# A change to a kernel

A Trainium2 kernel in raw Bass. Each change is traced through the code before it is run; then its result is given, and at the end why.

## The inputs

From the reference program:

~~~python
kernel_name = 'mk_audio_tower_d1_tok_aud1d256_r4_f6013a'
~~~

The reference program's inputs, by name, type and shape:

~~~text
x: float32 [16, 4000]
L0_attn_Wq: float32 [64, 512]
L0_attn_Wk: float32 [64, 512]
L0_attn_Wv: float32 [64, 512]
L0_attn_Wo: float32 [512, 64]
L0_ffn_sW1: float32 [64, 64]
L0_ffn_sb1: float32 [64]
L0_ffn_sW2: float32 [64, 128]
L0_ffn_sb2: float32 [128]
L0_ffn_sW3: float32 [128, 64]
L0_ffn_sb3: float32 [64]
L0_ffn_eW1: float32 [4, 64, 128]
L0_ffn_eb1: float32 [4, 128]
L0_ffn_eW2: float32 [4, 128, 64]
L0_ffn_eb2: float32 [4, 64]
L0_ffn_eW3: float32 [4, 64, 64]
L0_ffn_eb3: float32 [4, 64]
L0_ffn_gW: float32 [64, 4]
L0_ffn_gb: float32 [4]
~~~

## The kernel

This version passes the check below. Parts that the changes do not touch are left out, as marked.

~~~python
from contextlib import ExitStack
import numpy as np
import concourse.bass as bass
from concourse import mybir
ALU = mybir.AluOpType
ACT = mybir.ActivationFunctionType
F32 = mybir.dt.float32
F16 = mybir.dt.float16
I32 = mybir.dt.int32
AX_X = mybir.AxisListType.X
NB, NS = 16, 4000
UP, WIN = 4, 64
HOP = WIN // UP
NW = (UP * (NS - 1) + 1 - WIN) // WIN + 1
P = (NW + 1) // 2
TAP = 2 * HOP + 3
TAPS, TAPS0 = 36, 64
NBIN = WIN // 2 + 1
F, H, E = WIN, 8, 4
R = F // 2
NG = NB // 2
TB = 2 * P
TG = 2 * TB
QSCALE = 64.0
SCORE_SCALE = float(F) ** 0.5 / QSCALE
ALPHA, BETA = 0.12, 0.9
PARTS = ((0, 0, 2), (1, 0, 3), (0, 1, 4), (1, 1, 5), (2, None, 6), (3, None, 6))
EPS = 1e-5
STAGE = 512
OUT_BANK = (NG - 1) * (6,) + (7,)
def columns(sizes):
    at, out = 0, {}
    for name, n in sizes:
        out[name] = (at, at + n)
        at += n
    return out, at
CF, NCF = columns([("interp", 128), ("dft", 128), ("fold4", 128), ("minus_low", 1)])
CH, NCH = columns([("ident", 128), ("spread", 4 * 128)])
WA, NWA = columns([("q", H * F), ("k", H * F), ("v", H * F), ("o", H * F)])
WF, NWF = columns([("w1", E * 128 + F), ("gate", E), ("w2", E * F), ("w2s", 128), ("w3", 3 * F),
                   ("b1", E + 1), ("b2", 3), ("gb", E), ("b3", 2 * F)])
NV = 4 * E + 2
KV = 72
TAP_COLS = (slice(0, 4 * P), slice(4 * P, 8 * P), slice(8 * P, NB * P))
# ... lines 45 to 81 left out
def build(nc, x, cf_in, ch_in, wa_in, wf_in, out, y_dram):
    with ExitStack() as ctx:
        def sb(name, shape, dt=F32):
            return ctx.enter_context(nc.sbuf_tensor(name, shape, dt))
        def sem(name):
            return ctx.enter_context(nc.semaphore(name))
# ... lines 88 to 90 left out
        wf = sb("wf", [128, NWF])
# ... lines 92 to 96 left out
        H1 = area[:, 0:E * TG].rearrange("p (e n) -> p e n", e=E)
        H1s = area[:, E * TG:E * TG + 2 * TB].rearrange("p (s n) -> p s n", s=2)
        H2 = area[:, 2 * (E + 1) * TG:2 * (E + 4) * TG].rearrange("p (s k n) -> p s k n", s=2, k=3)
        square7 = sb("square7", [128, NB * P])
        mag = sb("mag", [P, NB * 2, NBIN + 1])
# ... lines 102 to 116 left out
        XT = sb("XT", [128, 3, TG], F16)
        YP = sb("YP", [128, 2, 2, 2, TG], F16)
        YS = sb("YS", [128, 3, H, TG], F16)
        H1p = YS[:].rearrange("p a h n -> p (a h n)")[:, 0:4 * E * TG].rearrange("p (s v e n) -> p s v e n", s=2, v=2, e=E)
        probs = sb("probs", [P, 3, 4, TB])
        ZS = sb("ZS", [128, 2, 2, TG])
# ... lines 123 to 127 left out
        x2s = sb("x2s", [P, 2, 4, 2 * F], F16)
        X2T = sb("X2T", [128, NG, TG], F16)
        w1h = sb("w1h", [128, E * 128 + F + E], F16)
        w1l = sb("w1l", [128, E * 128 + F + E], F16)
# ... lines 132 to 138 left out
        WT = sb("WT", [KV, NB, P], F16)
        H2r = sb("H2r", [128, 2, 2, TG])
        res = sb("res", [P, 2, 2, 2, F])
        ps = ctx.enter_context(nc.psum_tensor("ps", [128, 8, 512], F32))
        def half_bank(n, rows, tiles):
            return ps[0:rows, n, :].bitcast(F16)[:, 0:tiles * 128].rearrange("p (t n) -> p t n", t=tiles)
        ident16 = ch[:, slice(*CH["ident"])]
        interp_in, const_in, const16_in, attn_w_in, ffn_w_in = (
            sem(s) for s in ("interp_in", "const_in", "const16_in", "attn_w_in", "ffn_w_in"))
        taps_in = [sem(f"taps_in{q}") for q in range(3)]
        w16_set = sem("w16_set")
        warm_set, idle_set, pad_set, pad_pool, interp_mm, gsq_done, gauss_done, poly_done, sum_done = (
            sem(s) for s in ("warm_set", "idle_set", "pad_set", "pad_pool", "interp_mm", "gsq_done", "gauss_done", "poly_done", "sum_done"))
        dft_mm, sq_done, act1, dve1 = (sem(s) for s in ("dft_mm", "sq_done", "act1", "dve1"))
        wfold_mm, vfold_mm, wq_cp, wk_cp, wv_cp, wprod_mm, wprod_hi, wprod_lo, wout_mm, wout_cp = (
            sem(s) for s in ("wfold_mm", "vfold_mm", "wq_cp", "wk_cp", "wv_cp", "wprod_mm", "wprod_hi", "wprod_lo",
                             "wout_mm", "wout_cp"))
        xn_pool = sem("xn_pool")
        xs0_done, xs_pool, half_set, square_pool, centre_pool, token_pool, rstd_done = (
            sem(s) for s in ("xs0_done", "xs_pool", "half_set", "square_pool", "centre_pool", "token_pool", "rstd_done"))
        xt_mm, xt_cp, y_mm, y_hi, y_lo = (sem(s) for s in ("xt_mm", "xt_cp", "y_mm", "y_hi", "y_lo"))
        y_part_out = [[[sem(f"y_part_out{g}_{k}_{hl}") for hl in range(2)] for k in range(2)] for g in range(2)]
        y_out = [[sem(f"y_out{i}_{k}") for k in range(2)] for i in range(2)]
        y_in = [[sem(f"y_in{i}_{k}") for k in range(2)] for i in range(3)]
        yd_mm, yd_hi, yd_lo = (sem(s) for s in ("yd_mm", "yd_hi", "yd_lo"))
        s_mm, s_act, z_mm, z_cp = (sem(s) for s in ("s_mm", "s_act", "z_mm", "z_cp"))
        ao_mm, h2_done = (sem(s) for s in ("ao_mm", "h2_done"))
        mirrored, packed = sem("mirrored"), sem("packed")
        ln_dve, ln_pool, x2s_done, x2t_mm, x2t_cp = (sem(s) for s in ("ln_dve", "ln_pool", "x2s_done", "x2t_mm", "x2t_cp"))
        w1_split, w2_split, gate_mm, gate_dve, gate_act, b3_hi = (
            sem(s) for s in ("w1_split", "w2_split", "gate_mm", "gate_dve", "gate_act", "b3_hi"))
        route_done, wt_mm, wt_cp = (sem(s) for s in ("route_done", "wt_mm", "wt_cp"))
        l1_mm, l1_act, l1_dve, h1_hi, h1_lo, l2_mm, l2_act = (sem(s) for s in ("l1_mm", "l1_act", "l1_dve", "h1_hi", "h1_lo", "l2_mm", "l2_act"))
        wb_mm, mix_done, l3_mm, res_done = (
            sem(s) for s in ("wb_mm", "mix_done", "l3_mm", "res_done"))
        out_done = [sem("out_done0"), sem("out_done1")]
        block = ctx.enter_context(nc.Block())
        first, others, third, later = slice(0, 8), slice(8, 2 * NB), slice(8, 16), slice(16, 2 * NB)
        second, rest = slice(8, 16), slice(16, 2 * NB)
        def columns_of(b):
            return slice(0, TG) if b is None else slice(b * TB, (b + 1) * TB)
        unit_of = [(bb, half) for half in range(2) for bb in range(2)]
        def x_bank(g):
            return {0: 1, 2: 6}.get(g, 7)
        def y_bank(g, k):
            return 7 if g == 1 or (g, k) == (2, 1) else 6
        def stage_read(eng, g, k):
            eng.wait_ge(y_in[g % 3][k], sum(32 if n < 3 else 64 for n in range(g % 3, g + 1, 3) if n))
        @block.sync
        def _(sp):
            for i, cols in enumerate(TAP_COLS):
                if i == 1:
                    sp.wait_ge(pad_set, 2)
                elif i == 2:
                    sp.wait_ge(pad_pool, 1)
                rows = TAPS if i else TAPS0
                sp.dma_start(tapsT[0:rows, cols], x[0:rows, cols]).then_inc(taps_in[i], 16)
            sp.wait_ge(taps_in[2], 16)
            sp.dma_start(wa[:], wa_in).then_inc(attn_w_in, 16)
            sp.dma_start(ch[:], ch_in).then_inc(const16_in, 16)
            sp.dma_start(wf[:], wf_in).then_inc(ffn_w_in, 16)
            def send(g, k):
                if g < 3:
                    for hl, ready in enumerate((y_hi, y_lo)):
                        sp.wait_ge(ready, 2 * g + k - 1)
                        sp.dma_start(y_dram[g - 1][hl, k], YP[:, g % 2, hl, k, :]).then_inc(y_part_out[g - 1][k][hl], 16)
                    return
                sp.wait_ge(y_lo, 2 * g + k - 1)
                sp.dma_start(y_dram[g - 1][:, k, :, 0:TG].rearrange("h p n -> p h n"),
                             YP[:, g % 2, :, k, :]).then_inc(y_out[g % 2][k], 16)
            def read_back(g, k):
                if g < 3:
                    for hl in range(2):
                        sp.wait_ge(y_part_out[g - 1][k][hl], 16)
                        stage = y_dram[g - 1][hl, k]
                        src = bass.AP(stage.tensor, stage.offset, [[4 * TG, R], [0, 2], [1, 4 * TG]])
                        sp.dma_start(YS[F * hl:F * hl + F, g % 3, 4 * k:4 * k + 4, :].rearrange("p m n -> p (m n)"),
                                     src).then_inc(y_in[g % 3][k], 16)
                    return
                sp.wait_ge(y_out[g % 2][k], 16 * ((g - 1) // 2))
                sp.wait_ge(s_mm, 8 * (g - 3) + 4 * (k + 1))
                for hl in range(2):
                    stage = y_dram[g - 1][hl, k]
                    for copy in range(2):
                        src = bass.AP(stage.tensor, stage.offset, [[4 * STAGE, R], [STAGE, 4], [1, TG]])
                        sp.dma_start(YS[F * hl + copy:F * hl + F:2, g % 3, 4 * k:4 * k + 4, :], src).then_inc(y_in[g % 3][k], 16)
            send(1, 0)
# ... lines 226 to 246 left out
        def _(pe):
            mm = nc.tensor.matmul
            def keep_warm(count):
                for _ in range(count):
                    mm(ps[:, 0, :].rearrange("p (a n) -> p a n", a=4), warm[:],
                       warm[:].unsqueeze(1).broadcast_to([128, 4, 128]), start=True, stop=True)
            pe.wait_ge(warm_set, 1)
            keep_warm(6)
            pe.wait_ge(interp_in, 16)
            pe.wait_ge(pad_set, 1)
            for q in range(4):
                if q < 3:
                    pe.wait_ge(taps_in[q], 16)
                mm(ps[:, 4 + q, 0:4 * P], cf[:, slice(*CF["interp"])], tapsT[:, 4 * q * P:4 * (q + 1) * P],
                   start=True, stop=True).then_inc(interp_mm, 1)
            pe.wait_ge(const_in, 16)
            for q in range(4):
# ... lines 264 to 324 left out
            def y_project(g, k):
# ... lines 326 to 334 left out
                for i in range(4):
                    last = mm(ps[R * i:R * i + R, y_bank(g, k), 0:TG], scoreP[:, k, 8 * i:8 * i + 8, :].rearrange("p f m -> p (f m)"), XT[:, g % 3, :],
                              start=True, stop=True)
                last.then_inc(y_mm, 1)
            def y_part(i):
                p, b, bank = PARTS[i]
                cols = columns_of(b)
                if i == 0:
                    pe.wait_ge(xt_cp, 1)
                    pe.wait_ge(wprod_lo, 1)
                    pe.wait_ge(wout_cp, 1)
                if i == 5:
                    pe.wait_ge(yd_lo, 5)
                slot = 4 * (p % 2) + 2 * (p // 2)
                mm(ps[:, bank, cols], scoreW[:, slot:slot + 2].rearrange("p h f r -> p (h f r)"), XT[:, 0, cols],
                   start=True, stop=True).then_inc(yd_mm, 1)
            def scores(n):
                g, t = divmod(n, 8)
# ... lines 353 to 357 left out
                if g == 0:
                    key = (2 * bb + cj) * P
                    for i in range(2):
                        pair = 2 * half + i
                        pe.wait_ge(yd_lo, (5 if half else 3 if bb else 1) + i)
                        for hl in range(2):
                            for j in range(2):
                                last = mm(ps[0:P, 2 * (n % 2) + j, i * TB:(i + 1) * TB],
                                          XT[F * j:F * j + F, 0, key:key + P],
                                          YS[F * j:F * j + F, 0, 2 * pair + hl, bb * TB:(bb + 1) * TB],
                                          start=(hl == 0), stop=(hl == 1))
                    last.then_inc(s_mm, 1)
                    return
                for j in range(2):
                    for c in range(4):
                        k0, k1 = R * c, min(R * c + R, P)
                        last = mm(ps[k0:k1, 2 * (n % 2) + j, 0:TG].rearrange("p (h n) -> p h n", h=2),
                                  XT[:, g % 3, (2 * bb + cj) * P + k0:(2 * bb + cj) * P + k1],
                                  YS[:, g % 3, 4 * half + 2 * j:4 * half + 2 * j + 2, bb * TB:(bb + 1) * TB],
                                  start=True, stop=True)
                last.then_inc(s_mm, 1)
            def mix(n):
                g, t = divmod(n, 8)
# ... lines 381 to 388 left out
                for hh in range(4):
                    last = mm(ps[R * hh:R * hh + R, 4 + bb, half * TB:(half + 1) * TB],
                              xn[0:keys, 4 * g + 2 * bb + cj, :], probs[0:keys, n % 3, hh, :],
                              start=(cj == 0), stop=(cj == 1))
                last.then_inc(z_mm, 1)
            def attn_out(g):
                pe.wait_ge(z_cp, 4 * g + 4)
                for t in range(4):
                    for half in range(2):
                        for c in range(4):
                            q0, q1 = R * c, min(R * c + R, P)
                            last = mm(ps[q0:q1, 7, t * F:(t + 1) * F], ZS[:, g % 2, half, t * P + q0:t * P + q1],
                                      outW[:, half, :], start=(half == 0), stop=(half == 1))
                last.then_inc(ao_mm, 1)
            def x2_transpose(g):
                pe.wait_ge(x2s_done, g + 1)
                pe.wait_ge(h2_done, min(g + 2, NG))
                if g == NG - 1:
                    pe.wait_ge(x2t_cp, g)
                xt = half_bank(7, 128, 4)
                for i in range(4):
                    for c in range(4):
                        last = nc.tensor.transpose(xt[R * c:R * c + R, i, 0:P], x2s[:, g % 2, i, R * c:R * c + R],
                                                   ident16[0:P, 0:P])
                last.then_inc(x2t_mm, 1)
            def gates(r):
                bank = 6 + r
                if r == 0:
                    pe.wait_ge(w1_split, 5)
                    pe.wait_ge(y_lo, 2 * NG - 2)
                pe.wait_ge(x2t_cp, 4 * r + 4)
                for i in range(NB):
                    row = NB * r + i
                    last = mm(ps[0:P, bank, 2 * i * E:2 * (i + 1) * E],
                              X2T[:, row // 4, (row % 4) * P:(row % 4 + 1) * P],
                              wg[:].rearrange("p k e -> p (k e)"), start=True, stop=True)
                last.then_inc(gate_mm, 1)
            def routing_T(r):
                pe.wait_ge(route_done, r + 1)
                pe.wait_ge(w16_set, 1)
                wt = half_bank(6 + r, KV, 8)
                for b in range(8):
                    last = nc.tensor.transpose(wt[:, b, 0:P], w16[:, 8 * r + b, :], ident16[0:P, 0:P])
                last.then_inc(wt_mm, 1)
            x_transpose(0)
            for i in range(4):
                y_part(i)
            x_transpose(1)
            for n in range(8 * NG):
# ... lines 438 to 449 left out
                if n in (5, 6):
                    y_project(2, n - 5)
                if t == (2 if g == 1 else 1) and 1 <= g < NG - 2:
                    x_transpose(g + 2)
                if t == (3 if g == 1 else 2) and 1 <= g < NG - 2:
                    y_project(g + 2, 0)
                if t == (5 if g == 1 else 4) and 1 <= g < NG - 2:
                    y_project(g + 2, 1)
                if t == (6 if g == 1 else 3) and g >= 1:
                    if g + 2 < NG:
                        pe.wait_ge(xt_cp, g + 3)
                    else:
                        pe.wait_ge(x2t_cp, g - 2)
                    attn_out(g - 1)
                if t == 7 and g >= 2:
                    x2_transpose(g - 2)
                if n == 8 * (NG - 2) + 1:
                    gates(0)
            for n in (8 * NG - 2, 8 * NG - 1):
                mix(n)
            def layer1(g, e):
                n = (E + 1) * g + e
                if n >= 3:
                    pg, pu = divmod(n - 3, E + 1)
                    if pu < E:
                        pe.wait_ge(l1_act, E * pg + pu + 1)
                    else:
                        pe.wait_ge(l1_dve, pg + 1)
                for k, w in enumerate((w1h, w1l)):
                    for c in range(2):
                        if e < E:
                            last = mm(ps[F * c:F * c + F, n % 3, 0:TG], w[:, e * 128 + F * c:e * 128 + F * c + F],
                                      X2T[:, g, :], start=(k == 0), stop=(k == 1))
                        else:
                            last = mm(ps[F * c:F * c + F, n % 3, 0:TB].rearrange("p (b n) -> p b n", b=2),
                                      w[:, E * 128:E * 128 + F],
                                      X2T[:, g, :].rearrange("p (b c n) -> p b c n", b=2, c=2)[:, :, c, :],
                                      start=(k == 0), stop=(k == 1))
                last.then_inc(l1_mm, 1)
            def layer2(g, k):
                if g >= 1 and k == 0:
                    pe.wait_ge(l2_act, 3 * g)
                if k < 2:
                    if g == 0 and k == 0:
                        pe.wait_ge(w2_split, 2)
                    pe.wait_ge(h1_lo, E * g + 2 * k + 2)
                    for i, (w, h) in enumerate(((0, 0), (1, 0), (0, 1))):
                        for j in range(2):
                            e = 2 * k + j
                            last = mm(ps[F * j:F * j + F, 3 + k, 0:TG], w2p[:, w, e * F:(e + 1) * F],
                                      H1p[:, g % 2, h, e, :], start=(i == 0), stop=(i == 2))
                else:
                    pe.wait_ge(l2_act, 3 * g + 2)
                    pe.wait_ge(l1_dve, g + 1)
                    for m in range(2):
                        for c in range(2):
                            at = WF["w2s"][0] + F * m
                            last = mm(ps[F * m:F * m + F, 3 + c, 0:TB], wf[F * c:F * c + F, at:at + F],
                                      H1s[F * c:F * c + F, g % 2, :], start=True, stop=True)
                last.then_inc(l2_mm, 1)
            def spread(g, k):
                m = 2 * g + k
                if g % 4 == 0 and k == 0:
                    pe.wait_ge(wt_cp, g // 4 + 1)
                if m >= 1:
                    pe.wait_ge(mix_done, m)
                for c in range(2):
                    for e in range(2):
                        at = CH["spread"][0] + (2 * k + c) * 128 + F * e
                        o = ps[F * e:F * e + F, 5, 0:TG].rearrange("p (b c n) -> p b c n", b=2, c=2)[:, :, c, :]
                        last = mm(o, ch[0:KV, at:at + F], WT[:, 2 * g:2 * g + 2, :], start=True, stop=True)
                last.then_inc(wb_mm, 1)
            def layer3(g):
                pe.wait_ge(mix_done, 2 * g + 2)
                pe.wait_ge(l2_act, 3 * g + 3)
                if 1 <= g < NG - 1:
                    pe.wait_ge(res_done, g)
                for t in range(4):
                    b, c = divmod(t, 2)
                    for q0, q1 in ((0, F), (F, P)):
                        mm(ps[q0:q1, OUT_BANK[g], t * F:(t + 1) * F], WT[:, 2 * g + b, q0:q1], b3s[:, c * F:(c + 1) * F],
                           start=True, stop=False)
                    for k in range(3):
                        for q0, q1 in ((0, F), (F, P)):
                            last = mm(ps[q0:q1, OUT_BANK[g], t * F:(t + 1) * F],
                                      H2[:, g % 2, k, t * P + q0:t * P + q1],
                                      wf[:, WF["w3"][0] + k * F:WF["w3"][0] + (k + 1) * F],
                                      start=False, stop=(k == 2))
                last.then_inc(l3_mm, 1)
            pe.wait_ge(w1_split, 5)
            pe.wait_ge(s_act, 8 * NG)
# ... lines 541 to 582 left out
        def parts(rows):
            return xs[:, rows, :, 0], xs[:, rows, :, 1], xn[:, rows, :]
        dve1_at = {}
        gate_at = {}
        class Steps:
            def __init__(self, eng, s):
                self.eng, self.s, self.n = eng, s, 0
            def done(self, ins):
                ins.then_inc(self.s, 1)
                self.n += 1
                return self.n
            def wait(self, n=None):
                self.eng.wait_ge(self.s, self.n if n is None else n)
        @block.vector
        def _(dve):
# ... lines 598 to 610 left out
            def wide(row, rows, n, of):
                return of[:, row, rows].unsqueeze(2).broadcast_to([P, rows.stop - rows.start, n])
            def peaks(rows):
                return mag[:, rows, NBIN:NBIN + 1].broadcast_to([P, rows.stop - rows.start, NBIN])
            def power(rows, q):
                dve.wait_ge(sq_done, q)
                dve1_at["power", rows.start] = st.done(
                    v.tensor_tensor(spec2[:, rows, 1:NBIN - 1], spec2[:, rows, 1:NBIN - 1],
                                    spec2[:, rows, NBIN:F], ALU.add))
            def over(rows):
                dve1_at["over", rows.start] = st.done(
                    v.scalar_tensor_tensor(masked[:, rows, :], peaks(rows), -ALPHA, mag[:, rows, 0:NBIN],
                                           ALU.mult, ALU.add))
            def distance(rows):
                st.wait(st.done(v.tensor_tensor(masked[:, rows, :], masked[:, rows, :], mag[:, rows, 0:NBIN], ALU.mult)))
                dve1_at["dist", rows.start] = st.done(
                    v.scalar_tensor_tensor(dist[:, rows, :], peaks(rows), -BETA, masked[:, rows, :],
                                           ALU.mult, ALU.add))
# ... lines 629 to 645 left out
            def soft_minimum(rows):
                st.wait()
                dve1_at["token", rows.start] = st.done(
                    v.tensor_tensor(tok[:, rows, 0:NBIN], masked[:, rows, :], dist[:, rows, :], ALU.subtract))
            def total(rows, of, plus=0.0):
                st.wait()
                if plus:
                    st.done(v.scalar_tensor_tensor(norm[:, 1, rows], of[:, rows, 0], -plus, of[:, rows, R],
                                                   ALU.add, ALU.add))
                else:
                    st.done(v.tensor_tensor(norm[:, 1, rows], of[:, rows, 0], of[:, rows, R], ALU.add))
                st.wait(st.done(v.tensor_reduce(norm[:, 0, rows], of[:, rows, 0:NBIN], AX_X, ALU.add)))
                st.done(v.scalar_tensor_tensor(norm[:, 2, rows], norm[:, 0, rows], 2.0, norm[:, 1, rows],
                                               ALU.mult, ALU.subtract))
            def centre(rows):
                st.wait()
                dve1_at["centred", rows.start] = st.done(
                    v.scalar_tensor_tensor(mag[:, rows, 0:NBIN], wide(2, rows, NBIN, norm), -1.0 / F,
                                           tok[:, rows, 0:NBIN], ALU.mult, ALU.add))
            def square(rows):
                st.wait()
                st.done(v.tensor_tensor(masked[:, rows, :], mag[:, rows, 0:NBIN], mag[:, rows, 0:NBIN], ALU.mult))
            def variance(rows):
                st.wait()
                dve1_at["variance", rows.start] = st.done(
                    v.tensor_scalar(norm[:, 3, rows], norm[:, 2, rows], 1.0 / F, EPS, ALU.mult, ALU.add))
# ... lines 672 to 691 left out
            def x_take(g):
                dve.wait_ge(xt_mm, g + 1)
                if g >= 3:
                    dve.wait_ge(s_mm, 8 * (g - 2))
                v.tensor_copy(XT[:, g % 3, :].rearrange("p (t n) -> p t n", t=4),
                              half_bank(x_bank(g), 128, 4)[:, :, 0:P]).then_inc(xt_cp, 1)
            def y_cast(g, k):
                m = 2 * g + k - 2
                dve.wait_ge(y_mm, m + 1)
                if g in (3, 4):
                    dve.wait_ge(y_part_out[g - 3][k][0], 16)
                if g >= 5:
                    dve.wait_ge(y_out[g % 2][k], 16 * ((g - 3) // 2))
                v.tensor_copy(YP[:, g % 2, 0, k, :], ps[:, y_bank(g, k), 0:TG]).then_inc(y_hi, 1)
            def y_rest(g, k):
                m = 2 * g + k - 2
                dve.wait_ge(y_hi, m + 1)
                if g in (3, 4):
                    dve.wait_ge(y_part_out[g - 3][k][1], 16)
                v.tensor_tensor(YP[:, g % 2, 1, k, :], ps[:, y_bank(g, k), 0:TG], YP[:, g % 2, 0, k, :],
                                ALU.subtract).then_inc(y_lo, 1)
            def y_take(g, k):
                y_cast(g, k)
                y_rest(g, k)
            def z_take(g, u):
                bb, half = unit_of[u]
                dve.wait_ge(z_mm, 8 * g + 2 * u + 2)
                if g >= 2:
                    dve.wait_ge(ao_mm, g - 1)
                v.tensor_copy(ZS[:, g % 2, half, bb * TB:(bb + 1) * TB],
                              ps[:, 4 + bb, half * TB:(half + 1) * TB]).then_inc(z_cp, 1)
            def add_attention(g):
                rows = slice(4 * g, 4 * g + 4)
                dve.wait_ge(ao_mm, g + 1)
                dve.wait_ge(mirrored, 2)
                v.scalar_tensor_tensor(h2[:, rows, :], ps[0:P, 7, 0:4 * F].rearrange("p (t f) -> p t f", f=F), 0.0,
                                       tok[:, rows, :], ALU.max, ALU.add).then_inc(h2_done, 1)
            def centre2(g):
                rows = slice(4 * g, 4 * g + 4)
                dve.wait_ge(h2_done, g + 1)
                v.tensor_reduce(lnst[:, 0, :], h2[:, rows, :], AX_X, ALU.add).then_inc(ln_dve, 1)
                dve.wait_ge(ln_dve, 3 * g + 1)
                if g >= 1:
                    dve.wait_ge(x2s_done, g)
                v.scalar_tensor_tensor(ln[:], lnst[:, 0, :].unsqueeze(2).broadcast_to([P, 4, F]), -1.0 / F,
                                       h2[:, rows, :], ALU.mult, ALU.add).then_inc(ln_dve, 1)
            def squares2(g):
                dve.wait_ge(ln_pool, 5 * g + 1)
                v.tensor_reduce(lnst[:, 2, :], lnsq[:], AX_X, ALU.add).then_inc(ln_dve, 1)
            def x2_take(g):
                dve.wait_ge(x2t_mm, g + 1)
                v.tensor_copy(X2T[:, g, :].rearrange("p (t n) -> p t n", t=4),
                              half_bank(7, 128, 4)[:, :, 0:P]).then_inc(x2t_cp, 1)
            gst = Steps(dve, gate_dve)
            def step(ins):
                gst.wait(gst.done(ins))
            def per_token(row):
                return gs[:, row].unsqueeze(2).broadcast_to([P, NB, E])
            def gate_logits(r):
                if r:
                    dve.wait_ge(wt_mm, r)
                dve.wait_ge(gate_mm, r + 1)
                gb = wf[0:P, slice(*WF["gb"])].unsqueeze(1).broadcast_to([P, NB, E])
                step(v.tensor_reduce(gt[:, 0], ps[0:P, 6 + r, 0:2 * NB * E].rearrange("p (t k e) -> p t e k", k=2, e=E),
                                     AX_X, ALU.add))
                step(v.tensor_tensor(gt[:, 0], gt[:, 0], gb, ALU.add))
                step(v.tensor_reduce(gs[:, 0], gt[:, 0], AX_X, ALU.max))
                gst.done(v.tensor_tensor(gt[:, 0], gt[:, 0], per_token(0), ALU.subtract))
                gate_at["logits", r] = gst.n
            def gate_softmax(r):
                dve.wait_ge(gate_act, 4 * r + 2)
                step(v.reciprocal(gt[:, 2], gt[:, 2]))
                step(v.tensor_tensor(gt[:, 1], gt[:, 1], gt[:, 2], ALU.mult))
                gst.done(v.tensor_reduce(gs[:, 1], gt[:, 1], AX_X, ALU.add))
            def gate_scale(r):
                gst.wait()
                step(v.reciprocal(gs[:, 2], gs[:, 1]))
                gst.done(v.tensor_tensor(gt[:, 1], gt[:, 1], per_token(2), ALU.mult))
            def count_wins(d):
                gst.wait()
                gst.done(v.tensor_tensor(gt[:, 0, :, 0:E - d], gt[:, 0, :, 0:E - d], gt[:, 1 + d, :, 0:E - d], ALU.add))
                gst.wait()
                gst.done(v.tensor_tensor(gt[:, 0, :, d:E], gt[:, 0, :, d:E], gt[:, 1 + d, :, 0:E - d], ALU.subtract))
            def gate_wins_near(r):
                gst.wait()
                for e in range(E):
                    gst.done(v.memset(gt[:, 0, :, e], float(e)))
                for d in range(1, E):
                    gst.done(v.tensor_tensor(gt[:, 1 + d, :, 0:E - d], gt[:, 1, :, 0:E - d], gt[:, 1, :, d:E], ALU.is_ge))
                count_wins(1)
            def gate_wins_far(r):
                for d in range(2, E):
                    count_wins(d)
            def gate_gap(r):
                gst.wait()
                gst.done(v.tensor_scalar(gt[:, 2], gt[:, 0], float(E - 1), None, ALU.is_equal))
                step(v.tensor_scalar(gt[:, 3], gt[:, 0], float(E - 2), None, ALU.is_equal))
                step(v.tensor_tensor(gt[:, 4], gt[:, 2], gt[:, 3], ALU.subtract))
                step(v.tensor_tensor(gt[:, 4], gt[:, 4], gt[:, 1], ALU.mult))
                gst.done(v.tensor_reduce(gs[:, 4], gt[:, 4], AX_X, ALU.add))
                gate_at["gap", r] = gst.n
            def gate_rows(r):
                dve.wait_ge(gate_act, 4 * r + 4)
                gst.done(v.tensor_tensor(gt[:, 2], gt[:, 2], per_token(5), ALU.mult))
                step(v.tensor_tensor(gt[:, 3], gt[:, 3], per_token(6), ALU.mult))
                step(v.tensor_tensor(gt[:, 0], gt[:, 2], gt[:, 3], ALU.add))
                wv = w16[:, 8 * r:8 * r + 8, 0:2 * NV].rearrange("p b (c v) -> p b c v", c=2)
                weight = gt[:, 0].rearrange("p (b c) e -> p b c e", c=2)
                for k in (0, 2 * E):
                    gst.done(v.tensor_copy(wv[:, :, :, k:k + E], weight))
                step(v.memset(wv[:, :, :, 4 * E:NV], 1.0))
                gst.done(v.tensor_tensor(wv[:, :, :, E:2 * E], weight, wv[:, :, :, 0:E], ALU.subtract))
                v.tensor_tensor(wv[:, :, :, 3 * E:4 * E], weight, wv[:, :, :, 0:E], ALU.subtract).then_inc(route_done, 1)
            def routing_take(r):
                dve.wait_ge(wt_mm, r + 1)
                v.tensor_copy(WT[:, 8 * r:8 * r + 8, :], half_bank(6 + r, KV, 8)[:, :, 0:P]).then_inc(wt_cp, 1)
            def part_low(i):
                p, b, bank = PARTS[i]
                cols = columns_of(b)
                dve.wait_ge(yd_hi, i + 1)
                v.tensor_tensor(YS[:, 0, 2 * p + 1, cols], ps[:, bank, cols], YS[:, 0, 2 * p, cols],
                                ALU.subtract).then_inc(yd_lo, 1)
# ... lines 814 to 861 left out
                if g == NG - 2:
                    gate_logits(0)
                if g == NG - 1:
                    gate_wins_near(0)
                add_attention(g - 1)
                centre2(g - 1)
                if g == NG - 1:
                    gate_wins_far(0)
                z_take(g, 1)
                if g == NG - 1:
                    gate_gap(0)
                if g == NG - 2:
                    gate_softmax(0)
                    gate_scale(0)
                z_take(g, 2)
                x2_take(g - 2)
                squares2(g - 1)
            z_take(NG - 1, 3)
            gate_rows(0)
            def relu_shared(g):
                n = (E + 1) * g + E
                dve.wait_ge(l1_mm, n + 1)
                if g >= 2:
                    dve.wait_ge(l2_mm, 3 * (g - 1))
                v.tensor_scalar(H1s[:, g % 2, :], ps[:, n % 3, 0:TB], wf[:, WF["b1"][0] + E:WF["b1"][0] + E + 1],
                                0.0, ALU.add, ALU.max).then_inc(l1_dve, 1)
            def high1(g, e):
                dve.wait_ge(l1_act, E * g + e + 1)
                if g >= 2:
                    dve.wait_ge(l2_mm, 3 * (g - 2) + e // 2 + 1)
                v.tensor_copy(H1p[:, g % 2, 0, e, :], H1[:, e, :]).then_inc(h1_hi, 1)
            def weigh(g, k):
                dve.wait_ge(l2_act, 3 * g + k + 1)
                dve.wait_ge(wb_mm, 2 * g + k + 1)
                if g >= 2:
                    dve.wait_ge(l3_mm, g - 1)
                v.tensor_tensor(H2[:, g % 2, k, :], H2r[:, g % 2, k, :], ps[:, 5, 0:TG], ALU.mult).then_inc(mix_done, 1)
            def finish(g):
                dve.wait_ge(l3_mm, g + 1)
                if g >= 2:
                    dve.wait_ge(out_done[g % 2], 32 * (g // 2))
                v.tensor_tensor(res[:, g % 2].rearrange("p b c f -> p (b c) f"),
                                ps[0:P, OUT_BANK[g], 0:4 * F].rearrange("p (t f) -> p t f", f=F),
                                h2[:, 4 * g:4 * g + 4, :], ALU.add).then_inc(res_done, 1)
            for e in range(E):
                high1(0, e)
            relu_shared(0)
            routing_take(0)
            for g in range(NG + 1):
                if g < NG:
                    weigh(g, 0)
                if g + 1 < NG:
                    high1(g + 1, 0)
                if g == 0:
                    add_attention(NG - 1)
                    centre2(NG - 1)
                if g == 1:
                    x2_take(NG - 1)
                if g == 2:
                    gate_softmax(1)
                if g == 3:
                    gate_gap(1)
                if g < NG:
                    weigh(g, 1)
                if g + 1 < NG:
                    high1(g + 1, 1)
                if g == 0:
                    squares2(NG - 1)
                    x2_take(NG - 2)
                if g == 2:
                    gate_scale(1)
                if g + 1 < NG:
                    high1(g + 1, 2)
                    high1(g + 1, 3)
                if g == 3:
                    gate_rows(1)
# ... lines 938 to 950 left out
        def _(act):
            n_interp = CF["interp"][1]
            act.dma_start(cf[:, 0:n_interp], cf_in[:, 0:n_interp]).then_inc(interp_in, 16)
            act.dma_start(cf[:, n_interp:], cf_in[:, n_interp:]).then_inc(const_in, 16)
            fn = nc.scalar.activation
            for q in range(4):
                cols = slice(4 * q * P, 4 * (q + 1) * P)
                act.wait_ge(interp_mm, q + 1)
                fn(square7[:, cols], ps[:, 4 + q, 0:4 * P], ACT.Square, bias=-0.7).then_inc(gsq_done, 1)
                act.wait_ge(gsq_done, q + 1)
                fn(gauss[:, cols], square7[:, cols], ACT.Exp, scale=-0.5).then_inc(gauss_done, 1)
            def spectrum_square(q):
                act.wait_ge(dft_mm, q + 1)
                fn(spec2[:, 8 * q:8 * q + 8, :], ps[0:P, q, :].rearrange("p (t f) -> p t f", f=F),
                   ACT.Square).then_inc(sq_done, 1)
            spectrum_square(0)
            spectrum_square(1)
            act.wait_ge(idle_set, 1)
            fn(idle[:, 1:2], idle[:, 0:1], ACT.Sqrt)
            spectrum_square(2)
            spectrum_square(3)
            act.wait_ge(dve1, dve1_at["peak"])
            fn(mag[:, first, :], spec2[:, first, 0:NBIN + 1], ACT.Sqrt).then_inc(act1, 1)
            act.wait_ge(dve1, dve1_at["power", rest.start])
            fn(mag[:, others, 0:NBIN], spec2[:, others, 0:NBIN], ACT.Sqrt).then_inc(act1, 1)
            def mask(rows):
                act.wait_ge(dve1, dve1_at["over", rows.start])
                fn(masked[:, rows, :], masked[:, rows, :], ACT.Sigmoid).then_inc(act1, 1)
            def distance_plus(rows):
                act.wait_ge(dve1, dve1_at["dist", rows.start])
                fn(dist[:, rows, :], dist[:, rows, :], ACT.Exp).then_inc(idle_set, 1)
                act.wait_ge(idle_set, {0: 2, 8: 3}[rows.start])
                fn(dist[:, rows, :], dist[:, rows, :], ACT.Ln, bias=1.0).then_inc(act1, 1)
            mask(first)
            act.wait_ge(wfold_mm, 1)
            fn(wkT[:].rearrange("p a n -> p (a n)"), ps[:, 5, 0:H // 2 * R], ACT.Copy).then_inc(wk_cp, 1)
            mask(others)
            distance_plus(first)
            distance_plus(others)
            act.wait_ge(vfold_mm, 1)
            fn(wvT[:].rearrange("p h n -> p (h n)"), ps[0:F, 3, 0:H * R], ACT.Copy).then_inc(wv_cp, 1)
            act.wait_ge(wprod_mm, 1)
            fn(scoreW[:].rearrange("p (i s) f r -> p i (s f r)", i=2), ps[:, 6:8, 0:4 * F],
               ACT.Copy, scale=QSCALE).then_inc(wprod_hi, 1)
            fn(idle[:, 2:3], idle[:, 0:1], ACT.Sigmoid)
            act.wait_ge(wout_mm, 1)
            fn(outW[:].rearrange("p a f -> p (a f)"), ps[:, 2, 0:2 * F], ACT.Copy).then_inc(wout_cp, 1)
            def part_high(i):
                p, b, bank = PARTS[i]
                cols = columns_of(b)
                act.wait_ge(yd_mm, i + 1)
                fn(YS[:, 0, 2 * p, cols], ps[:, bank, cols], ACT.Copy).then_inc(yd_hi, 1)
            for i in range(4):
                part_high(i)
            def gate_sigmoids(r):
                act.wait_ge(gate_dve, gate_at["logits", r])
                fn(gt[:, 1], gt[:, 0], ACT.Sigmoid).then_inc(gate_act, 1)
                fn(gt[:, 2], gt[:, 0], ACT.Sigmoid, scale=-1.0).then_inc(gate_act, 1)
            def gap_sigmoids(r):
                act.wait_ge(gate_dve, gate_at["gap", r])
                fn(gs[:, 5], gs[:, 4], ACT.Sigmoid).then_inc(gate_act, 1)
                fn(gs[:, 6], gs[:, 4], ACT.Sigmoid, scale=-1.0).then_inc(gate_act, 1)
            for n in range(8 * NG):
                act.wait_ge(s_mm, n + 1)
                if n >= 3:
                    act.wait_ge(z_mm, n - 2)
                fn(probs[:, n % 3].rearrange("p (j h) n -> p j (h n)", j=2), ps[0:P, 2 * (n % 2):2 * (n % 2) + 2, 0:TG],
                   ACT.Sigmoid, scale=SCORE_SCALE).then_inc(s_act, 1)
                if n in (0, 2):
                    part_high(4 + n // 2)
                if n == 8 * (NG - 2) + 4:
                    gate_sigmoids(0)
                if n == 8 * (NG - 1) + 7:
                    gap_sigmoids(0)
            def relu1(g, e):
                n = (E + 1) * g + e
                act.wait_ge(l1_mm, n + 1)
                if g >= 1:
                    act.wait_ge(h1_lo, E * (g - 1) + e + 1)
                fn(H1[:, e, :], ps[:, n % 3, 0:TG], ACT.Relu,
                   bias=wf[:, WF["b1"][0] + e:WF["b1"][0] + e + 1]).then_inc(l1_act, 1)
            def relu2(g, k):
                n = 3 * g + k
                act.wait_ge(l2_mm, n + 1)
                if g >= 2:
                    act.wait_ge(l3_mm, g - 1)
                if k < 2:
                    dst, src = H2r[:, g % 2, k, :], ps[:, 3 + k, 0:TG]
                else:
                    dst = H2[:, g % 2, 2, :].rearrange("p (b c n) -> p c b n", b=2, c=2)
                    src = ps[:, 3:5, 0:TB].rearrange("p c (b n) -> p c b n", b=2)
                fn(dst, src, ACT.Relu,
                   bias=wf[:, WF["b2"][0] + k:WF["b2"][0] + k + 1]).then_inc(l2_act, 1)
            for e in range(E):
                relu1(0, e)
            for g in range(NG):
                for k in range(3):
                    relu2(g, k)
                    if g + 1 < NG:
                        relu1(g + 1, k)
                    if g + 1 < NG and k == 2:
                        relu1(g + 1, 3)
                    if g == 1 and k == 2:
                        gate_sigmoids(1)
                    if g == 3 and k == 1:
                        gap_sigmoids(1)
        @block.gpsimd
        def _(pool):
            v = nc.gpsimd
            v.memset(warm[:], 0.0).then_inc(warm_set, 1)
            v.memset(tapsT[:, 8 * P:NB * P], 0.0).then_inc(pad_pool, 1)
            v.memset(half_neg[:], -0.5).then_inc(half_set, 1)
            v.memset(idle[:], 0.0).then_inc(idle_set, 1)
            v.memset(w16[:, :, 2 * NV:KV], 0.0).then_inc(w16_set, 1)
            pool.wait_ge(half_set, 1)
            def inverse_deviation(rows, of):
                pool.wait_ge(dve1, dve1_at["variance", of.start])
                v.tensor_tensor(norm[:, 4, rows], norm[:, 3, rows], half_neg[0:P, rows],
                                ALU.pow).then_inc(rstd_done, 1)
            def split_rows(g):
                rows = slice(4 * g, 4 * g + 4)
                pool.wait_ge(rstd_done, min(g + 2, 7))
                v.tensor_tensor(xn[:, rows, :], mag[:, rows, 0:R],
                                norm[:, 4, rows].unsqueeze(2).broadcast_to([P, 4, R]), ALU.mult).then_inc(xn_pool, 1)
                high, low, full = parts(rows)
                pool.wait_ge(xn_pool, 2 * g - 1)
                v.tensor_copy(high, full).then_inc(xn_pool, 1)
                pool.wait_ge(xn_pool, 2 * g)
                v.tensor_tensor(low, full, high, ALU.subtract).then_inc(xs_pool, 1)
            def norm2(g):
                pool.wait_ge(ln_dve, 3 * g + 2)
                v.tensor_tensor(lnsq[:], ln[:], ln[:], ALU.mult).then_inc(ln_pool, 1)
                pool.wait_ge(ln_dve, 3 * g + 3)
                v.tensor_scalar(lnst[:, 3, :], lnst[:, 2, :], 1.0 / F, EPS, ALU.mult, ALU.add).then_inc(ln_pool, 1)
                pool.wait_ge(ln_pool, 5 * g + 2)
                v.tensor_tensor(lnst[:, 4, :], lnst[:, 3, :], half_neg[0:P, 0:4], ALU.pow).then_inc(ln_pool, 1)
                pool.wait_ge(ln_pool, 5 * g + 3)
                v.tensor_tensor(x2[:], ln[:], lnst[:, 4, :].unsqueeze(2).broadcast_to([P, 4, F]),
                                ALU.mult).then_inc(ln_pool, 1)
                pool.wait_ge(ln_pool, 5 * g + 4)
                if g >= 2:
                    pool.wait_ge(x2t_mm, g - 1)
                v.tensor_copy(x2s[:, g % 2, :, 0:F], x2[:]).then_inc(ln_pool, 1)
                pool.wait_ge(ln_pool, 5 * g + 5)
                v.tensor_tensor(x2s[:, g % 2, :, F:2 * F], x2[:], x2s[:, g % 2, :, 0:F],
                                ALU.subtract).then_inc(x2s_done, 1)
            pool.wait_ge(dve1, dve1_at["squares", first.start])
            for g in range(2):
                rows = slice(4 * g, 4 * g + 4)
                v.tensor_tensor(norm[:, 4, rows], norm[:, 2, rows], half_neg[0:P, rows], ALU.pow).then_inc(rstd_done, 1)
            pool.wait_ge(rstd_done, 2)
            v.tensor_scalar(norm[:, 4, 4:8], norm[:, 4, 4:8], float(F) ** 0.5, None, ALU.mult).then_inc(rstd_done, 1)
            split_rows(1)
            pool.wait_ge(wprod_lo, 1)
            for k in range(2):
                v.tensor_copy(scoreP[:, k].rearrange("p f (j i) -> p i j f", i=2),
                              scoreW[:, :, :, 0].rearrange("p (i a j) f -> p i a j f", i=2, a=2)[:, :, k]).then_inc(packed, 1)
            def square_rows(rows):
                v.tensor_tensor(masked[:, rows, :], mag[:, rows, 0:NBIN], mag[:, rows, 0:NBIN],
                                ALU.mult).then_inc(square_pool, 1)
            pool.wait_ge(dve1, dve1_at["total", third.start])
            v.tensor_scalar(norm[:, 5, third], norm[:, 2, third], 1.0 / F, None, ALU.mult).then_inc(centre_pool, 1)
            pool.wait_ge(centre_pool, 1)
            v.tensor_tensor(mag[:, third, 0:NBIN], tok[:, third, 0:NBIN],
                            norm[:, 5, third].unsqueeze(2).broadcast_to([P, third.stop - third.start, NBIN]),
                            ALU.subtract).then_inc(centre_pool, 1)
            pool.wait_ge(centre_pool, 2)
            square_rows(third)
            pool.wait_ge(act1, 6)
            v.tensor_tensor(tok[:, later, 0:NBIN], masked[:, later, :], dist[:, later, :],
                            ALU.subtract).then_inc(token_pool, 1)
# ... lines 1122 to 1124 left out
            split_rows(3)
            pool.wait_ge(dve1, dve1_at["centred", later.start])
            square_rows(later)
            pool.wait_ge(token_pool, 1)
            for rows in (slice(0, 16), later):
                v.tensor_copy(tok[:, rows, NBIN:F], tok[:, rows, NBIN - 2:0:-1]).then_inc(mirrored, 1)
            inverse_deviation(slice(16, 20), later)
            split_rows(4)
            pool.wait_ge(ffn_w_in, 16)
            v.tensor_copy(w1h[:], wf[:, 0:E * 128 + F + E]).then_inc(w1_split, 1)
            pool.wait_ge(w1_split, 1)
            v.tensor_tensor(w1l[:], wf[:, 0:E * 128 + F + E], w1h[:], ALU.subtract).then_inc(w1_split, 1)
            b3 = wf[0:KV, slice(*WF["b3"])]
            v.tensor_copy(b3h[:], b3).then_inc(b3_hi, 1)
            pool.wait_ge(b3_hi, 1)
            v.tensor_scalar(b3h[:], b3h[:], cf[0:KV, slice(*CF["minus_low"])], None, ALU.mult).then_inc(b3_hi, 1)
            pool.wait_ge(b3_hi, 2)
            v.tensor_tensor(b3s[:], b3h[:], b3, ALU.add).then_inc(w1_split, 1)
            G0 = E * 128 + F
            pool.wait_ge(w1_split, 2)
            v.tensor_copy(wg[:, 0, :], w1h[:, G0:G0 + E]).then_inc(w1_split, 1)
            v.tensor_copy(wg[:, 1, :], w1l[:, G0:G0 + E]).then_inc(w1_split, 1)
            w2 = wf[:, slice(*WF["w2"])]
            v.tensor_copy(w2p[:, 0, :], w2).then_inc(w2_split, 1)
            pool.wait_ge(w2_split, 1)
            v.tensor_tensor(w2p[:, 1, :], w2, w2p[:, 0, :], ALU.subtract).then_inc(w2_split, 1)
            inverse_deviation(slice(20, 32), later)
            for g in range(1, NG):
                if 5 <= g + 3 < NG:
                    split_rows(g + 3)
                norm2(g - 1)
            def low1(g, e):
                pool.wait_ge(h1_hi, E * g + e + 1)
                if g >= 2:
                    pool.wait_ge(l2_mm, 3 * (g - 2) + e // 2 + 1)
                v.tensor_tensor(H1p[:, g % 2, 1, e, :], H1[:, e, :], H1p[:, g % 2, 0, e, :],
                                ALU.subtract).then_inc(h1_lo, 1)
            for e in range(E):
                low1(0, e)
            norm2(NG - 1)
            for g in range(1, NG):
                for e in range(E):
                    low1(g, e)
def stacked(*blocks):
    return np.concatenate([a for a, n in blocks for _ in range(n)], axis=0)
def kernel(**inputs):
    import concourse.bacc as bacc
    from concourse.bass_utils import run_bass_kernel_spmd
    a = {k: np.asarray(v) for k, v in inputs.items()}
    ffn = {k[len("L0_ffn_"):]: v for k, v in a.items() if k.startswith("L0_ffn_")}
    f32 = np.float32
    wo = a["L0_attn_Wo"].reshape(F, H * F)
    by_head = [a["L0_attn_W" + c].reshape(F, F, H).transpose(0, 2, 1).reshape(F, H * F) for c in "qkv"]
    wa = np.concatenate([*by_head, wo], axis=1)
    wf = np.zeros((128, NWF), f32)
    def put(name, at, rows, block):
        c0 = WF[name][0] + at
        wf[rows:rows + block.shape[0], c0:c0 + block.shape[1]] = block
    for half in range(2):
        for e in range(E):
            put("w1", e * 128, half * F, ffn["eW1"][e])
        put("w1", E * 128, half * F, ffn["sW1"])
        put("gate", 0, half * F, ffn["gW"])
    for e in range(E):
        put("w2", e * F, 0, ffn["eW2"][e])
        put("w3", (e // 2) * F, (e % 2) * F, ffn["eW3"][e])
        put("b1", e, 0, ffn["eb1"][e][:, None])
# ... lines 1192 to 1207 left out
    arrays = {"x_in": taps.reshape(TAPS0, NB * P), "cf_in": cf, "ch_in": ch,
              "wa_in": np.ascontiguousarray(wa), "wf_in": wf}
    nc = bacc.Bacc("TRN2", target_bir_lowering=False, num_devices=1)
    aps = [nc.dram_tensor(n, v.shape, mybir.dt.from_np(v.dtype), kind="ExternalInput").ap() for n, v in arrays.items()]
    out = nc.dram_tensor("tower_out", (NB, NW, F), F32, kind="ExternalOutput").ap()
    y_stage = [nc.dram_tensor(f"y_stage{g}", (2, 2, 128, TG if g < 3 else STAGE), F16, kind="Internal").ap()
               for g in range(1, NG)]
    build(nc, *aps, out, y_stage)
    r = run_bass_kernel_spmd(nc, [arrays], core_ids=[0])
    return r.results[0]["tower_out"]
~~~

## The check

Each version is built for the chip and then run in the instruction-level simulator with its race detector on. The run must end, and the outputs must be finite and agree with the reference within bounds. A version can fail by a data race, a semaphore race, a deadlock, NaN or inf, wrong values, a read of memory that it has not written, or a refusal by the build. The simulator fills memory that was never written with NaN and refuses most reads of bytes that still belong to an earlier tile.

## Change 1, to the kernel above

~~~diff
--- before.py
+++ after.py
@@ -168,7 +168,7 @@
         w1_split, w2_split, gate_mm, gate_dve, gate_act, b3_hi = (
             sem(s) for s in ("w1_split", "w2_split", "gate_mm", "gate_dve", "gate_act", "b3_hi"))
         route_done, wt_mm, wt_cp = (sem(s) for s in ("route_done", "wt_mm", "wt_cp"))
-        l1_mm, l1_act, l1_dve, h1_hi, h1_lo, l2_mm, l2_act = (sem(s) for s in ("l1_mm", "l1_act", "l1_dve", "h1_hi", "h1_lo", "l2_mm", "l2_act"))
+        l1_mm, l1_act, l1_dve, h1_hi, h1_hi_act, h1_lo, l2_mm, l2_act = (sem(s) for s in ("l1_mm", "l1_act", "l1_dve", "h1_hi", "h1_hi_act", "h1_lo", "l2_mm", "l2_act"))
         wb_mm, mix_done, l3_mm, res_done = (
             sem(s) for s in ("wb_mm", "mix_done", "l3_mm", "res_done"))
         out_done = [sem("out_done0"), sem("out_done1")]
@@ -178,6 +178,10 @@
         def columns_of(b):
             return slice(0, TG) if b is None else slice(b * TB, (b + 1) * TB)
         unit_of = [(bb, half) for half in range(2) for bb in range(2)]
+        def high_on_act(g, e):
+            return e == E - 1 and g <= NG // 2
+        def high_count(g, e):
+            return sum(1 for n in range(1, g + 1) for i in range(E if n < g else e + 1) if not high_on_act(n, i))
         def x_bank(g):
             return {0: 1, 2: 6}.get(g, 7)
         def y_bank(g, k):
@@ -490,9 +494,18 @@
                 if g >= 1 and k == 0:
                     pe.wait_ge(l2_act, 3 * g)
                 if k < 2:
-                    if g == 0 and k == 0:
+                    if g == 0:
+                        pe.wait_ge(l1_act, 2 * k + 2)
+                        for j in range(2):
+                            e = 2 * k + j
+                            last = mm(ps[F * j:F * j + F, 3 + k, 0:TG],
+                                      wf[:, WF["w2"][0] + e * F:WF["w2"][0] + (e + 1) * F], H1[:, e, :],
+                                      start=True, stop=True)
+                        last.then_inc(l2_mm, 1)
+                        return
+                    if g == 1 and k == 0:
                         pe.wait_ge(w2_split, 2)
-                    pe.wait_ge(h1_lo, E * g + 2 * k + 2)
+                    pe.wait_ge(h1_lo, E * (g - 1) + 2 * k + 2)
                     for i, (w, h) in enumerate(((0, 0), (1, 0), (0, 1))):
                         for j in range(2):
                             e = 2 * k + j
@@ -886,8 +899,10 @@
                 v.tensor_scalar(H1s[:, g % 2, :], ps[:, n % 3, 0:TB], wf[:, WF["b1"][0] + E:WF["b1"][0] + E + 1],
                                 0.0, ALU.add, ALU.max).then_inc(l1_dve, 1)
             def high1(g, e):
+                if high_on_act(g, e):
+                    return
                 dve.wait_ge(l1_act, E * g + e + 1)
-                if g >= 2:
+                if g >= 3:
                     dve.wait_ge(l2_mm, 3 * (g - 2) + e // 2 + 1)
                 v.tensor_copy(H1p[:, g % 2, 0, e, :], H1[:, e, :]).then_inc(h1_hi, 1)
             def weigh(g, k):
@@ -903,8 +918,6 @@
                 v.tensor_tensor(res[:, g % 2].rearrange("p b c f -> p (b c) f"),
                                 ps[0:P, OUT_BANK[g], 0:4 * F].rearrange("p (t f) -> p t f", f=F),
                                 h2[:, 4 * g:4 * g + 4, :], ALU.add).then_inc(res_done, 1)
-            for e in range(E):
-                high1(0, e)
             relu_shared(0)
             routing_take(0)
             for g in range(NG + 1):
@@ -1025,10 +1038,17 @@
             def relu1(g, e):
                 n = (E + 1) * g + e
                 act.wait_ge(l1_mm, n + 1)
-                if g >= 1:
-                    act.wait_ge(h1_lo, E * (g - 1) + e + 1)
+                if g == 1:
+                    act.wait_ge(l2_mm, e // 2 + 1)
+                if g >= 2:
+                    act.wait_ge(h1_lo, E * (g - 2) + e + 1)
                 fn(H1[:, e, :], ps[:, n % 3, 0:TG], ACT.Relu,
                    bias=wf[:, WF["b1"][0] + e:WF["b1"][0] + e + 1]).then_inc(l1_act, 1)
+            def high1(g, e):
+                act.wait_ge(l1_act, E * g + e + 1)
+                if g >= 3:
+                    act.wait_ge(l2_mm, 3 * (g - 2) + e // 2 + 1)
+                fn(H1p[:, g % 2, 0, e, :], H1[:, e, :], ACT.Copy).then_inc(h1_hi_act, 1)
             def relu2(g, k):
                 n = 3 * g + k
                 act.wait_ge(l2_mm, n + 1)
@@ -1050,6 +1070,8 @@
                         relu1(g + 1, k)
                     if g + 1 < NG and k == 2:
                         relu1(g + 1, 3)
+                        if high_on_act(g + 1, 3):
+                            high1(g + 1, 3)
                     if g == 1 and k == 2:
                         gate_sigmoids(1)
                     if g == 3 and k == 1:
@@ -1154,14 +1176,14 @@
                     split_rows(g + 3)
                 norm2(g - 1)
             def low1(g, e):
-                pool.wait_ge(h1_hi, E * g + e + 1)
-                if g >= 2:
+                if high_on_act(g, e):
+                    pool.wait_ge(h1_hi_act, g)
+                else:
+                    pool.wait_ge(h1_hi, high_count(g, e))
+                if g >= 3:
                     pool.wait_ge(l2_mm, 3 * (g - 2) + e // 2 + 1)
                 v.tensor_tensor(H1p[:, g % 2, 1, e, :], H1[:, e, :], H1p[:, g % 2, 0, e, :],
                                 ALU.subtract).then_inc(h1_lo, 1)
-            for e in range(E):
-                low1(0, e)
-            norm2(NG - 1)
             for g in range(1, NG):
                 for e in range(E):
                     low1(g, e)
~~~

### Trace

1. Hunks in the order of the diff.
 - Semaphores: a new name `h1_hi_act` is added to the layer-1 group.
 - Helpers: `high_on_act(g, e)` is true for e = 3 and g <= 4. `high_count(g, e)` counts the high halves left on the vector queue from g = 1.
 - `layer2`: g = 0 with k < 2 now multiplies `wf` w2 by `H1` in F32, into banks 3 and 4. The `w2_split` wait moves to g = 1, and the `h1_lo` target drops by E.
 - Vector `high1`: it skips the units that go to ACT, and its `l2_mm` wait starts at g = 3.
 - Vector main line: the `high1(0, e)` loop is removed.
 - Scalar `relu1`: new waits on `l2_mm` for g = 1 and on `h1_lo` with a shifted count for g >= 2. A scalar `high1` writes `H1p[:, g % 2, 0, e, :]`.
 - Scalar loop: `high1(g + 1, 3)` follows `relu1(g + 1, 3)`.
 - Pool: `low1` picks its semaphore, and its `l2_mm` wait starts at g = 3. The loop `low1(0, e)` and the line `norm2(NG - 1)` are removed.

2. Do the `h1_hi` counts agree? `high_count(1, 0..2)` gives 1, 2, 3. For g = 2 it gives 4, 5, 6, and for g = 4 it ends at 12. At g = 5, where `high_on_act` is false, e = 0 gives 13 and e = 3 gives 16; at g = 7 the last is 24. The vector queue issues `high1(g, 0..3)` in that order and skips e = 3 while g <= 4, so it makes 3*4 + 4*3 = 24 increments. The scalar side increments `h1_hi_act` once for each of g = 1..4, and `low1(g, 3)` waits for g. These counts close.

3. Do the shifted `h1_lo` counts agree? `low1` now runs for g = 1..7, so `low1(g, e)` is increment 4*(g-1) + e + 1. `layer2(1, 0)` waits for 2, `layer2(1, 1)` for 4, and `layer2(7, 1)` for 28, which is the last. `relu1(2, 0)` waits for 1, the increment of `low1(1, 0)`, the last reader of the old `H1[:, 0, :]`. The shift is consistent.

4. Is the g = 0 product legal and ordered? Both operands, `wf` and `H1`, are F32 in SBUF; the output is TG columns in one PSUM bank, starting at partition 0 or F. `pe.wait_ge(l1_act, 2 * k + 2)` covers e = 2k and 2k+1, because `relu1` increments per unit. `wf` was loaded before: PE passed `w1_split` >= 5, whose increments follow `pool.wait_ge(ffn_w_in, 16)`. The overwrite of `H1` by `relu1(1, e)` waits `l2_mm` >= e//2 + 1, which is the increment of `layer2(0, e // 2)`. This closes for the operands.

5. Bank 4 lost a chain. Formerly `layer2(0, 1)` waited on `h1_lo`, which followed vector `high1(0, e)`, which stood after `z_take(NG - 1, 3)`, a reader of bank 4 + bb. Now its wait is `l1_act` 4. Does another wait order the z reads before it? `attn_out` holds `pe.wait_ge(z_cp, 4 * g + 4)`, so a call with g = 7 would wait for 32, but its place is in lines 541 to 582, which are left out. This point stays open and is given no weight.

6. Is the reuse of `H1p` safe when g = 2 loses its `l2_mm` wait? Slot g % 2 = 0 is first written at g = 2, since g = 0 no longer writes it. At g = 3 the wait is 3*1 + e//2 + 1, the increment of `layer2(1, e // 2)`, the prior reader of slot 1. The scalar `high1` also waits `l1_act` >= E*g + e + 1 for its own engine's `relu1`. At (1, 3) that is 8, which `relu1(1, 3)` supplies. This closes.

7. Which work leaves with the removed pool block? `low1(0, e)` is replaced by step 4. The other line, `norm2(NG - 1)`, is not about `H1p` at all. The remaining calls are in `for g in range(1, NG):` with `norm2(g - 1)`, so the indices are 0..6. NG = NB // 2 = 8. Does anything restore index 7? The diff adds no call, and the final pool loop calls only `low1`. The left-out pool lines 1122 to 1124 stand before `split_rows(3)`, are unaltered, and precede the first squares of group 0; a seventh index there would have made a double call beside the removed one.

8. Count `ln_pool`. One `norm2` increments it five times: `lnsq`, `lnst[:, 3, :]`, `lnst[:, 4, :]`, `x2` and the high half of `x2s`. Seven calls give 35. `x2s_done` ends at 7.

9. Who needs more? In the vector tail, at g == 0, `squares2(NG - 1)` runs `dve.wait_ge(ln_pool, 5 * g + 1)` with g = 7, that is 36. The value stops at 35. The call is not conditional on data, and `squares2` stands before `x2_take(NG - 2)`, `high1(1, 2)` and everything after on that queue.

10. Does the vector queue reach that wait, or does something fail sooner? `centre2(7)` waits `x2s_done` >= 7, which `norm2(6)` supplies. `weigh(0, 0)` and `weigh(0, 1)` need `l2_act` 1 and 2 and `wb_mm` 1 and 2, which PE and ACT can give from g = 0. `high1(1, 1)` needs `l1_act` 6. Whether PE holds earlier depends on left-out lines, yet an earlier stop would still be a hang. After the stop, pool `low1(1, 2)` waits `h1_hi` >= 3, while the vector queue has issued only `high1(1, 0)` and `high1(1, 1)`, so pool stops at 2. PE's `layer2(1, 1)` waits `h1_lo` >= 4 and gets 2. `x2_transpose(7)` would wait `x2s_done` >= 8 and gets 7. The queues all come to rest with unmet waits.

11. Could the missing step show as stale values instead? That would need `squares2(7)` to proceed on old `lnsq`; its wait on 36 forbids it, so no output of the last groups is stored.

12. Weighing: the new counts, the slot reuse and the F32 product hold on the printed lines. The bank 4 order in step 5 is only an open possibility. The removal of `norm2(NG - 1)` is certain on every schedule: `ln_pool` tops out at 35 against a wait for 36. The forecast is a hang with the vector queue stuck in `squares2(NG - 1)`.

Verdict before the run: it deadlocks (chance of passing: 2 in 100).

### Result

The version deadlocked.

~~~text
DeadlockException: Deadlock detected!
simulate(): machine quiescent with 36 timeline(s) still parked — deadlock:
  core 0 I-174: parked on SemWait { wait: SyncWait { sync_type: semaphore, id: 199, ant_name: Some("res_done"), wait_mode: sem_ge_imm, wait_value: Some(1), wait_reg: None }, receive_overhead_ns: 0 }
  core 0 I-2008: parked on SemWait { wait: SyncWait { sync_type: semaphore, id: 193, ant_name: Some("h1_lo"), wait_mode: sem_ge_imm, wait_value: Some(4), wait_reg: None }, receive_overhead_ns: 29 }
  core 0 I-3140: parked on SemWait { wait: SyncWait { sync_type: semaphore, id: 175, ant_name: Some("ln_pool"), wait_mode: sem_ge_imm, wait_value: Some(36), wait_reg: None }, receive_overhead_ns: 7 }
[cut]
~~~

## Trying a fix

Steps 7 to 9 found it: the parked wait for `ln_pool` 36 is `squares2(NG - 1)`, while seven `norm2` calls supply 35. `h1_lo` 4 is `layer2(1, 1)`, starved behind it. The repair restores `norm2(NG - 1)` before the `low1` loop, where it stood. The message is cut.

~~~diff
--- before.py
+++ after.py
@@ -1184,5 +1184,6 @@
                     pool.wait_ge(l2_mm, 3 * (g - 2) + e // 2 + 1)
                 v.tensor_tensor(H1p[:, g % 2, 1, e, :], H1[:, e, :], H1p[:, g % 2, 0, e, :],
-                                ALU.subtract).then_inc(h1_lo, 1)
+                                 ALU.subtract).then_inc(h1_lo, 1)
+            norm2(NG - 1)
             for g in range(1, NG):
                 for e in range(E):
~~~

The eighth `norm2` brings `ln_pool` to 40 and `x2s_done` to 8. It holds pool until `squares2(NG - 1)`, but the vector work before that needs no `low1` of group 1, so no cycle appears. The remaining risk is step 5: `layer2(0, 1)` may overwrite bank 4 before `z_take` has read it, unless a left-out `attn_out` call or another wait stands earlier on PE. Such an order is likely, since the tail must call `attn_out(NG - 1)`. Chance of passing: 83 in 100.

The patched version passed the check.

The run confirms that the eighth `norm2` lets every queue end, with outputs in bounds; the patched version was not run on a chip. It cures the fault and keeps the F32 product for g = 0 and the move of four high halves to ACT. It gives up only the deletion of `norm2(NG - 1)`, which the rest of the change did not call for. The forecast's claim that no cycle appears also rests on the order of PE's calls in the left-out lines 541 to 582; the passing run bears it out. The forecast's remark on `attn_out` guessed at left-out lines; the check found no conflict on bank 4.

## Why change 1 failed

The deciding rule comes from the code: a wait needs as many increments as its target, and each `norm2` call supplies five. Before the change, the line after the `low1(0, e)` loop was the eighth call.

Its place fits the vector queue: its first wait, `ln_dve` 23, is met by `centre2(NG - 1)`, which precedes `squares2(NG - 1)` there, and its next, `ln_dve` 24, by `squares2(NG - 1)`, which needs only the first increment of this `norm2`.

A chip would hang too, since the semaphore can never reach 36; the Trainium skill's page "Debugging Trainium Hangs" names unsatisfiable semaphore waits as a cause of hangs (not run).

The trace in hindsight. The forecast of the trace was right, and steps 7 to 9 decided it. Recounted, `high_count` ends at 24, `h1_lo` would end at 28 and `x2s_done` stops at 7, as the trace says. The message bears out step 10's `h1_lo` target.

Step 7 inferred that the unprinted pool lines hold no further `norm2` call; the wait left parked settles that. The parked wait for `res_done` 1 goes further than step 11: no `finish` runs before the stop, so no group's output is stored.

Step 5 rested on left-out lines about bank 4. The call it names, `z_take(NG - 1, 3)`, has `bb` = 1 and reads bank 5; the last reader of bank 4 is `z_take(NG - 1, 2)`, which stands before it on the vector queue, so the old chain covered that read too. The patched version keeps the same `layer2(0, 1)` and passed, so the check found no conflict there.

To carry over. When a change deletes a block from one engine's queue, list every call in it, including the ones unrelated to the change's purpose, and recount the final value of each semaphore they increment against the largest wait on it.
